# A change to a kernel

A Trainium2 kernel in raw Bass. Each change is traced through the code before it is run; then its result is given, and at the end why.

## The inputs

From the reference program:

~~~python
kernel_name = 'mk_adaln_ffn_d1_seqx_r8_919c57'
~~~

The reference program's inputs, by name, type and shape:

~~~text
x: float32 [16, 128, 128]
fside_Bx1x1024x16_0: float32 [16, 1, 128, 16]
cond_1024: float32 [16, 128]
L0_cond_W: float32 [128, 128]
L0_cond_fc_bias: float32 [128]
L0_ffn_gate_w: float32 [16, 128]
L0_ffn_up_w: float32 [16, 512, 128]
L0_ffn_up_b: float32 [16, 512]
L0_ffn_gw: float32 [16, 512, 128]
L0_ffn_gb: float32 [16, 512]
L0_ffn_down_w: float32 [16, 128, 512]
L0_ffn_down_b: float32 [16, 128]
L0_ffn_sh_gate_w: float32 [256, 128]
L0_ffn_sh_up_w: float32 [256, 128]
L0_ffn_sh_down_w: float32 [128, 256]
~~~

## The kernel

This version passes the check below. Parts that the changes do not touch are left out, as marked.

~~~python
from contextlib import ExitStack
import concourse.bass as bass
from concourse import mybir
ALU = mybir.AluOpType
ACT = mybir.ActivationFunctionType
AX_X = mybir.AxisListType.X
F32 = mybir.dt.float32
BF16 = mybir.dt.bfloat16
I32 = mybir.dt.int32
F32R = mybir.dt.float32r
F16 = mybir.dt.float16
I16 = mybir.dt.int16
P = 128
B = 16
T = B * P
R = 16
E = 16
CAP = T * 2 // E
CT = CAP // P
F = 512
FC = F // P
SH = 256
SC = SH // P
K = P // E
CH = T // K
HB = CH // P
ROW = P + E
UPPER = [4.0 ** (6 - n) for n in range(7)]
LOWER = [4.0 ** (7 - n) for n in range(8)]
STEPS = len(UPPER) + len(LOWER)
C_WT, C_COND, C_FCB = 0, 128, 144
C_FIRST = C_FCB + 1
C_GATE, C_ID, C_J, C_UNIT = C_FIRST, C_FIRST + 240, C_FIRST + 368, C_FIRST + 370
C_NEXT = C_UNIT + 3 * STEPS
C_N = C_NEXT + 3 * STEPS
WARM = 8
IN_STEPS = [0, 1, 2, 3, 4, 6, 7, 8, 9, 10, 11, 12, 13]
OUT_STEPS = [2, 3, 4, 5, 7, 8, 9, 10, 11, 12, 13, 14]
ROWS_STEPS = [1, 1, 2, 3, 4, 5, 10, 11]
ROWS_ORDER = [2, 1, 0, 3]
UPPER_STEP, LOWER_STEPS = 6, [1, 7]
GATE_AT = P - E
B_ONES, B_HALF, B_LOW, B_IOTA = 0, P, 2 * P, 3 * P
B_BLK = B_IOTA + P * B
B_NEG = B_BLK + E * B
B_N = B_NEG + E * B
V = 16
GROUPS = [(0, 1), (1, 1), (2, 2), (4, 4), (8, 4), (12, 4)]
AHEAD = 5
ROWS_N, Y_N, OWN = 8, 4, 9
S_G, S_U, S_D = 0, SH, 2 * SH
S_N = 3 * SH
G_G, G_U, G_GB, G_UB = 0, F, 2 * F, 2 * F + FC
G_N = 2 * F + 2 * FC
def moe_program(nc, xT, fsT, cf, cb, shw, wgu, wd, down_b, out):
    ctx = ExitStack()
    with ctx:
        def sb(name, shape, dt=F32):
            return ctx.enter_context(nc.sbuf_tensor(name, shape, dt))
        def sem(name):
            return ctx.enter_context(nc.semaphore(name))
        table = nc.dram_tensor("h_and_scores", (T, ROW), F32, kind="Internal").ap()
# ... lines 63 to 76 left out
        place = sb("place", [P, 1])
        coarse_at = sb("coarse_at", [P, 1])
        place4 = sb("place4", [P, 1])
        passed = sb("passed", [P, 3])
        coarse = sb("coarse", [P, CH], mybir.dt.uint16)
        fine = sb("fine", [P, CH], mybir.dt.uint16)
        higher = sb("higher", [P, CH], BF16)
        signs = sb("signs", [P, CH])
# ... lines 85 to 94 left out
        ident16 = sb("ident16", [P, P], F16)
        thr = sb("thr", [P, 1])
        place_of = sb("place_of", [P, CH], I16)
        high = sb("high", [P, B, E], I16)
        low = sb("low", [P, B, E], I16)
        digit = sb("digit", [P, V, E], I16)
        number = sb("number", [P, B, E], F16)
        spread_at = {n: sb(f"spread_at{n}", [V * n, n, V // 2], F16) for n in (1, 2, 4)}
        tile_at = {n: sb(f"tile_at{n}", [V * n, CT], F16) for n in (1, 2, 4)}
        high_is = [sb(f"high_is{i}", [P, B * V * 4], F16) for i in range(2)]
        low_is = sb("low_is", [P, B * V * 4], F16)
        numbered = [sb(f"numbered{i}", [P, B * V * 4], F16) for i in range(2)]
        spread = sb("spread", [V * 4, 4, V // 2, V], F16)
        idx = sb("idx", [P, E, CT], I32)
        sh_silu = [sb(f"sh_silu{i}", [P, SH]) for i in range(2)]
        sh_act = [sb(f"sh_act{i}", [P, SH]) for i in range(2)]
        first = sb("first", [P, B, P])
        rows = [sb(f"rows{i}", [P, CT, ROW]) for i in range(ROWS_N)]
# ... lines 113 to 115 left out
        w_hi = [sb(f"w_hi{i}", [P, 2 * F], F32R) for i in range(2)]
        w_lo = [sb(f"w_lo{i}", [P, 2 * F], F32R) for i in range(2)]
# ... lines 118 to 123 left out
        wgu_sb = [t[:] for t in wgu_own] + [t[:, 0:G_N] for t in flat] + [wgu_own[e][:] for e in range(2)]
        wd_sb = [t[:] for t in wd_own] + [t[:, G_N:G_N + F].rearrange("p (f o) -> p f o", o=P) for t in flat] + [
            wd_own[e][:] for e in range(2)]
        low_banks = ctx.enter_context(nc.psum_tensor("low_banks", [P, 4, 512], F32))
        high_banks = ctx.enter_context(nc.psum_tensor("high_banks", [P, 4, 512], F32))
        down_banks = low_banks[:, 1:3, :]
        bank = [low_banks[:, i, :] for i in range(4)] + [high_banks[:, i, :] for i in range(4)]
        WT = cf_sb[:, C_WT:C_WT + P]
# ... lines 132 to 136 left out
        halves = score[:].bitcast(mybir.dt.uint16).rearrange("p (c two) -> p c two", two=2)
        lower = cb_sb[:, B_LOW:B_LOW + P]
        from_one = cb_sb[:, B_IOTA:B_IOTA + V * E].rearrange("p (v e) -> p v e", e=E)
# ... lines 140 to 149 left out
        hrow_ready = sem("hrow_ready")
        logits_ready, score_ready, scoreT, hscore_ready = (
            sem("logits_ready"), sem("score_ready"), sem("scoreT"), sem("hscore_ready"))
        counted, counted_act, summed, cand_ready, fine_ready, coarse_ready, higher_ready = (
            sem("counted"), sem("counted_act"), sem("summed"), sem("cand_ready"), sem("fine_ready"),
            sem("coarse_ready"), sem("higher_ready"))
        sh_gu, sh_silu_ready, sh_act_ready, sh_down, first_ready = (
            sem("sh_gu"), sem("sh_silu_ready"), sem("sh_act_ready"), sem("sh_down"), sem("first_ready"))
        rank_counted, offs_ready, slot_ready, slotT, chain = (
# ... lines 159 to 161 left out
        tables_ready, numbered_ready, grid_ready = sem("tables_ready"), sem("numbered_ready"), sem("grid_ready")
        spread_ready, idx_summed, idx_ready = sem("spread_ready"), sem("idx_summed"), sem("idx_ready")
        gathered = [sem(f"gathered{i}") for i in range(ROWS_N)]
        scattered = [sem(f"scattered{i}") for i in range(Y_N)]
        xin_T, x_hi_ready, x_lo_ready = sem("xin_T"), sem("x_hi_ready"), sem("x_lo_ready")
        w_hi_ready, w_lo_ready = sem("w_hi_ready"), sem("w_lo_ready")
        gu_ready, silu_ready, act_ready = sem("gu_ready"), sem("silu_ready"), sem("act_ready")
        down_ready, y_read, y_done = sem("down_ready"), sem("y_read"), sem("y_done")
        def landed(e, slots, each=16):
            return (e // slots + 1) * each
        def by_block(t, size):
            return t[:, 0:B * V * size].rearrange("p (b v e) -> p b v e", b=B, e=size)
        def group_of(e):
            return [n for n, (at, size) in enumerate(GROUPS) if at <= e < at + size][0]
        def index_bank(n):
            return bank[5] if n == 1 else bank[0]
        def low_at(g):
            return 4 if g else 0
        sh_bank = [bank[1], bank[7]]
        rows_bank = [bank[5], bank[6], bank[2], bank[3]]
        def shared_behind(n, finish, start):
            if n in IN_STEPS:
                start(IN_STEPS.index(n))
            if n in OUT_STEPS:
                finish(OUT_STEPS.index(n))
        def load_fs(queue, n):
            queue.dma_start(fs_sb[32 * n:32 * n + R, :, :], fsT.rearrange("r (g n) o -> r g n o", n=4)[:, :, n, :]
                            ).then_inc(ld_fs[n], 16)
        block = ctx.enter_context(nc.Block())
        @block.sync
        def _(sp):
            for n in range(2):
                load_fs(sp, n)
            for g in range(4):
                sp.dma_start(xT_sb[:, 4 * g:4 * g + 4, :], xT[:, 4 * g:4 * g + 4, :]).then_inc(ld_x[g], 16)
                if g == 1:
                    sp.dma_start(cf_sb[:, C_FIRST:], cf[:, C_FIRST:]).then_inc(ld_cf, 16)
            sp.dma_start(cb_sb[:, 0:B_IOTA + V * E], cb[:, 0:B_IOTA + V * E]).then_inc(ld_cb, 16)
            sp.dma_start(cb_sb[:, B_IOTA + V * E:], cb[:, B_BLK:B_BLK + E * B]).then_inc(ld_cb, 16)
            sp.dma_start(sh_sb[:], shw).then_inc(ld_sh, 16)
            def load_weights(e):
                sp.dma_start(wgu_sb[e], wgu[e]).then_inc(ld_wgu[e], 16)
                sp.dma_start(wd_sb[e], wd[e]).then_inc(ld_wd[e], 16)
            for e in range(2):
                load_weights(e)
            sp.dma_start(db_sb[:], down_b.partition_broadcast(P)).then_inc(ld_db, 16)
            for e in range(2, OWN):
                load_weights(e)
            sp.wait_ge(y_ready, B)
            load_weights(OWN)
            sp.wait_ge(hrow_ready, 4)
            sp.wait_ge(hscore_ready, 1)
            trows = table.rearrange("(b p) c -> p b c", p=P)
            for n in range(2):
                sp.dma_start(trows[:, 8 * n:8 * n + 8, :], hrow[:, 8 * n:8 * n + 8, :]).then_inc(table_done[n], 16)
            orows = out.rearrange("b p c -> p b c")
            sp.wait_ge(first_ready, 8)
            sp.dma_start(orows[:, 0:8, :], first[:, 0:8, :]).then_inc(first_done[0], 16)
            for n in range(2):
                sp.wait_ge(table_done[n], 16)
            load_weights(OWN + 1)
            sp.wait_ge(first_ready, B)
            sp.dma_start(orows[:, 8:16, :], first[:, 8:16, :]).then_inc(first_done[1], 16)
            for e in range(OWN + 2, OWN + 4):
                load_weights(e)
            for n in range(2):
                sp.wait_ge(first_done[n], 16)
            load_weights(OWN + 4)
            for e in range(OWN + 5, E):
                sp.wait_ge(act_ready, (e - OWN - 4) * FC)
                sp.wait_ge(down_ready, e - OWN - 4)
                load_weights(e)
            for e in range(E - Y_N, E):
                sp.wait_ge(scattered[e % Y_N], landed(e, Y_N, 16 * CT))
        @block.tensor
        def _(pe):
            def keep_warm(n, to=bank[7]):
                for _ in range(n):
                    pe.matmul(to[:, :], nc.const_aps.tensor(1.0, [P, P], BF16),
                              nc.const_aps.tensor(1.0, [P, 512], BF16), start=True, stop=True)
            keep_warm(WARM)
            def low_rank(g):
                if g > 1:
                    pe.wait_ge(weff_ready, g)
                for n in range(4):
                    f = fs_sb[32 * n:32 * n + R, g, :]
                    mm = pe.matmul(bank[low_at(g) + n][:, g * P:(g + 1) * P], f, f, start=True, stop=True)
                mm.then_inc(lowrank_ready, 1)
            def project(g):
                pe.wait_ge(weff_ready, g + 1)
                pe.wait_ge(ld_x[g], 16)
                for b in range(4 * g, 4 * g + 4):
                    if g:
                        pe.wait_ge(h_ready, b - 3)
                    pe.matmul(bank[b % 4][:, g * P:(g + 1) * P], weff[:, b, :], xT_sb[:, b, :],
                              start=True, stop=True).then_inc(y_ready, 1)
# ... lines 258 to 266 left out
            def h_rows(g):
                for b in range(4 * g, 4 * g + 4):
                    tr = pe.transpose(rows_bank[g][:, b % 4 * P:(b % 4 + 1) * P], hT[:, b * P:(b + 1) * P], ident)
                tr.then_inc(hrow_T, 1)
# ... lines 271 to 284 left out
            def shared_in(t):
                if t > 1:
                    pe.wait_ge(sh_act_ready, t - 1)
                for c in range(2 * SC):
                    mm = pe.matmul(sh_bank[t % 2][:, c * P:(c + 1) * P], sh_sb[:, c * P:(c + 1) * P],
                                   hT[:, t * P:(t + 1) * P], start=True, stop=True)
                mm.then_inc(sh_gu, 1)
            def shared_out(t, chunks=range(SC)):
                if 0 in chunks:
                    if t:
                        pe.wait_ge(first_ready, t)
                    else:
                        pe.wait_ge(hrow_ready, 1)
                    pe.matmul(bank[2][:, 0:P], xT_sb[:, t, :], ident, start=True, stop=False)
                    pe.wait_ge(sh_act_ready, t + 1)
                for c in chunks:
                    mm = pe.matmul(bank[2][:, 0:P], sh_act[t % 2][:, c * P:(c + 1) * P],
                                   sh_sb[:, S_D + c * P:S_D + (c + 1) * P], start=False, stop=(c == SC - 1))
                if SC - 1 in chunks:
                    mm.then_inc(sh_down, 1)
            def sum_counts(n):
                pe.wait_ge(counted, n + 1)
                if n >= len(UPPER):
                    pe.wait_ge(higher_ready, 1)
                    pe.matmul(bank[0][:, 0:3], ones, cnt[:, 3:4].broadcast_to([P, 3]), start=True, stop=False)
                pe.matmul(bank[0][:, 0:2], ones, cnt[:, 0:2], start=n < len(UPPER), stop=n < len(UPPER))
                pe.wait_ge(counted_act, n + 1)
                pe.matmul(bank[0][:, 2:3], half, cnt[:, 2:3], start=n < len(UPPER), stop=True).then_inc(summed, 1)
# ... lines 313 to 341 left out
            def grid(n):
                pe.wait_ge(numbered_ready, n + 1)
                if n > 1:
                    pe.wait_ge(idx_ready, n if n > 2 else 1)
                size = GROUPS[n][1]
                for b in range(B):
                    at = slice(b * V * size, (b + 1) * V * size)
                    mm = pe.matmul(index_bank(n)[0:V * size, 0:V * size], high_is[n % 2][:, at], numbered[n % 2][:, at],
                                   start=(b == 0), stop=(b == B - 1))
                mm.then_inc(grid_ready, 1)
            def columns(n):
                size = GROUPS[n][1]
                pe.wait_ge(spread_ready, n + 1)
                for e in range(size):
                    mm = pe.matmul(index_bank(n)[:, 256 + CT * e:256 + CT * (e + 1)],
                                   spread[0:V * size, e].rearrange("k h v -> k (h v)"), tile_at[size][:],
                                   start=True, stop=True)
                mm.then_inc(idx_summed, 1)
            def transpose_rows(e):
                pe.wait_ge(gathered[e % ROWS_N], landed(e, ROWS_N, 16 * CT))
                if e:
                    pe.wait_ge(x_lo_ready, e)
                for c in range(CT):
                    tr = pe.transpose(bank[3][:, c * P:(c + 1) * P], rows[e % ROWS_N][:, c, 0:P], ident)
                tr.then_inc(xin_T, 1)
            def gate_up(e):
                p = e % 2
                pe.wait_ge(x_lo_ready, e + 1)
                pe.wait_ge(w_lo_ready, e * 2 + 2)
                for f in range(FC):
                    if e:
                        pe.wait_ge(act_ready, (e - 1) * FC + (f + 1))
                    for n in range(2):
                        w = slice(n * F + f * P, n * F + (f + 1) * P)
                        to = bank[4 + f][:, n * CAP:(n + 1) * CAP]
                        pe.matmul(to, w_hi[p][:, w], x_hi[p][:], start=True, stop=False)
                        pe.matmul(to, w_hi[p][:, w], x_lo[p][:], start=False, stop=False)
                        mm = pe.matmul(to, w_lo[p][:, w], x_hi[p][:], start=False, stop=True)
                    mm.then_inc(gu_ready, 1)
            def down(e):
                pe.wait_ge(ld_wd[e], 16)
                if e:
                    pe.wait_ge(y_read, e)
                for f in range(FC):
                    pe.wait_ge(act_ready, e * FC + (f + 1))
                    for c in range(CT):
                        mm = pe.matmul(down_banks[:, c, 0:P], act_sb[e % 2][:, f, c * P:(c + 1) * P],
                                       wd_sb[e][:, f, :], start=(f == 0), stop=(f == FC - 1))
                        if e == E - 1 and f == FC - 1:
                            mm.then_inc(down_ready, 1)
                if e < E - 1:
                    mm.then_inc(down_ready, 1)
            pe.wait_ge(tables_ready, 1)
            grid(0)
            columns(0)
            shared_out(14)
            grid(1)
            shared_out(15)
            columns(1)
            keep_warm(8)
            grid(2)
            columns(2)
            pe.wait_ge(first_ready, B)
            keep_warm(6)
            transpose_rows(0)
            for e in range(E):
                gate_up(e)
                if e < 3:
                    grid(e + 3)
                if e + 1 < E:
                    transpose_rows(e + 1)
                down(e)
                if e < 3:
                    columns(e + 3)
        @block.scalar
        def _(act):
            act.dma_start(cf_sb[:, 0:C_FIRST], cf[:, 0:C_FIRST]).then_inc(ld_wt, 16)
# ... lines 419 to 427 left out
            def upper_weights(e, n):
                if n == 0:
                    act.wait_ge(ld_wgu[e], 16)
                    if e >= 2:
                        act.wait_ge(gu_ready, (e - 1) * FC)
                act.activation(w_hi[e % 2][:, n * F:(n + 1) * F], wgu_sb[e][:, n * F:(n + 1) * F], ACT.Copy
                               ).then_inc(w_hi_ready, 1)
# ... lines 435 to 437 left out
            def count_third(n):
                act.wait_ge(cand_ready, n + 1)
                if n:
                    act.wait_ge(summed, n)
                if n == 1:
                    act.wait_ge(coarse_ready, 1)
                if n == len(UPPER):
                    act.wait_ge(fine_ready, 1)
                with nc.allow_low_precision(reason="integers up to 256"):
                    data = (coarse[:] if n else halves[:, :, 1]) if n < len(UPPER) else fine[:]
                    act.activation(signs[:], data, ACT.Sign,
                                   bias=cand[:, 2:3], accum_out=cnt[:, 2:3]).then_inc(counted_act, 1)
            def shared_read(t):
                act.wait_ge(sh_gu, t + 1)
                if t > 1:
                    act.wait_ge(sh_act_ready, t - 1)
                act.activation(sh_silu[t % 2][:], sh_bank[t % 2][:, 0:SH], ACT.Silu).then_inc(sh_silu_ready, 1)
            def shared_y(t):
                act.wait_ge(sh_down, t + 1)
                act.activation(first[:, t, :], bank[2][:, 0:P], ACT.Copy).then_inc(first_ready, 1)
            def copy_rows(g, blocks):
                act.wait_ge(hrow_T, 1 + ROWS_ORDER.index(g))
                return act.activation(hrow[:, 4 * g + blocks.start:4 * g + blocks.stop, 0:P],
                                      rows_bank[g][:, blocks.start * P:blocks.stop * P].rearrange(
                                          "p (b o) -> p b o", o=P), ACT.Copy)
            count_third(0)
            act.activation(coarse[:], halves[:, :, 1], ACT.Copy).then_inc(coarse_ready, 1)
            act.activation(spare[:, 1:2], warm[:, 0:1], ACT.Silu)
            upper_weights(0, 0)
            for n in range(1, STEPS):
                count_third(n)
                shared_behind(n - 1, shared_y, shared_read)
                for m in range(len(ROWS_STEPS)):
                    if ROWS_STEPS[m] == n:
                        part = copy_rows(ROWS_ORDER[m // 2], slice(m % 2 * 2, m % 2 * 2 + 2))
                        if m % 2:
                            part.then_inc(hrow_ready, 1)
                if n == UPPER_STEP:
                    upper_weights(0, 1)
                if n == 1:
                    act.wait_ge(scoreT, 1)
                    act.activation(hrow[:, :, P:ROW].rearrange("p (k h) e -> p h k e", h=HB),
                                   bank[4][:, 0:CH].rearrange("p (h k e) -> p h k e", h=HB, k=K), ACT.Copy
                                   ).then_inc(hscore_ready, 1)
            shared_behind(STEPS - 1, shared_y, shared_read)
            for n in range(2):
                upper_weights(1, n)
            shared_read(13)
            shared_y(12)
            shared_read(14)
# ... lines 488 to 491 left out
            def read_rows(e):
                act.wait_ge(gathered[e % ROWS_N], landed(e, ROWS_N, 16 * CT))
                act.activation(weight[e % 4][:], rows[e % ROWS_N][:, :, P + e], ACT.Copy)
                act.wait_ge(xin_T, e + 1)
                if e >= 2:
                    act.wait_ge(gu_ready, (e - 1) * FC)
                act.activation(x_hi[e % 2][:], bank[3][:, 0:CAP], ACT.Copy).then_inc(x_hi_ready, 1)
            def silus(e):
                for f in range(FC):
                    act.wait_ge(gu_ready, e * FC + (f + 1))
                    if e:
                        act.wait_ge(act_ready, (e - 1) * FC + (f + 1))
                    act.activation(silu[:, f, :], bank[4 + f][:, 0:CAP], ACT.Silu,
                                   bias=wgu_sb[e][:, G_GB + f:G_GB + f + 1]).then_inc(silu_ready, 1)
# ... lines 506 to 528 left out
        def _(pool):
            def gather(e, c):
                if c == 0:
                    pool.wait_ge(idx_ready, group_of(e) + 1)
                    if e >= ROWS_N:
                        pool.wait_ge(x_hi_ready, e - ROWS_N + 1)
                pool.indirect_dma_start(rows[e % ROWS_N][:, c, :], None, table,
                                        bass.IndirectOffsetOnAxis(ap=idx[:, e, c:c + 1], axis=0)
                                        ).then_inc(gathered[e % ROWS_N], 16)
            def scatter(e):
                if e:
                    pool.wait_ge(scattered[(e - 1) % Y_N], landed(e - 1, Y_N, 16 * CT))
                for c in range(CT):
                    if c == 0 or e == E - 1:
                        pool.wait_ge(y_done, e + 1 + c)
                    pool.indirect_dma_start(out.rearrange("b p c -> (b p) c"),
                                            bass.IndirectOffsetOnAxis(ap=idx[:, e, c:c + 1], axis=0),
                                            y_sb[e % Y_N][:, c, :], None, compute_op=ALU.add
                                            ).then_inc(scattered[e % Y_N], 16)
            for n in range(2):
                pool.wait_ge(table_done[n], 16)
            tiles = [(e, c) for e in range(E) for c in range(CT)]
            for e, c in tiles[:CT * AHEAD]:
                gather(e, c)
            for n in range(2):
                pool.wait_ge(first_done[n], 16)
            at = CT * AHEAD
            for e in range(E):
                scatter(e)
                ahead = 1 if e % 3 == 2 else 2
                for g, c in tiles[at:at + ahead]:
                    gather(g, c)
                at += ahead
        @block.vector
        def _(dve):
            linked = [0]
            def link(ins):
                linked[0] += 1
                ins.then_inc(chain, 1)
                dve.wait_ge(chain, linked[0])
# ... lines 569 to 582 left out
            link(dve.tensor_copy(cand[:], cf_sb[:, C_NEXT:C_NEXT + 3]))
            dve.engine_nop().then_inc(cand_ready, 1)
            dve.wait_ge(ld_cb, 32)
            dve.tensor_scalar(number[:], block_at, token, None, ALU.add)
            dve.tensor_scalar(digit[:], from_one, -1.0, None, ALU.add)
            for size in (1, 2, 4):
                half = V // 2 * size
                with nc.allow_low_precision(reason="zeros and ones"):
                    dve.tensor_reduce(tile_at[size][:], ident[0:V * size, 0:V * size].rearrange(
# ... lines 592 to 598 left out
            def shared_mul(t):
                dve.wait_ge(sh_silu_ready, t + 1)
                if t > 1:
                    dve.wait_ge(sh_down, t - 1)
                dve.tensor_tensor(sh_act[t % 2][:], sh_silu[t % 2][:], sh_bank[t % 2][:, SH:2 * SH], ALU.mult
                                  ).then_inc(sh_act_ready, 1)
            def lower_weights(e, n):
                dve.wait_ge(w_hi_ready, e * 2 + (n + 1))
                dve.tensor_tensor(w_lo[e % 2][:, n * F:(n + 1) * F], wgu_sb[e][:, n * F:(n + 1) * F],
                                  w_hi[e % 2][:, n * F:(n + 1) * F], ALU.subtract).then_inc(w_lo_ready, 1)
            dve.wait_ge(score_ready, 1)
            for n in range(STEPS):
                upper = n < len(UPPER)
                data = (coarse[:] if n else halves[:, :, 1]) if upper else fine[:]
                first_step = n in (0, len(UPPER))
                last_step = n in (len(UPPER) - 1, STEPS - 1)
                if n == 1:
                    dve.wait_ge(coarse_ready, 1)
                if n == len(UPPER):
                    dve.tensor_scalar(higher[:], coarse[:], coarse_at[:], None, ALU.is_gt, ALU.add,
                                      accum_out=cnt[:, 3:4]).then_inc(higher_ready, 1)
                for j in range(2):
                    c = dve.tensor_scalar(hits[:, j, :], data, cand[:, j:j + 1], -CH / 2, ALU.is_ge, ALU.add,
                                          accum_out=cnt[:, j:j + 1])
                c.then_inc(counted, 1)
                if not first_step:
                    link(dve.tensor_scalar(place4[:], place[:], 4.0, None, ALU.mult))
                if n in LOWER_STEPS:
                    m = LOWER_STEPS.index(n)
                    dve.wait_ge(w_hi_ready, 1)
                    part = dve.tensor_tensor(w_lo[0][:, m * CAP:(m + 1) * CAP], wgu_sb[0][:, m * CAP:(m + 1) * CAP],
                                             w_hi[0][:, m * CAP:(m + 1) * CAP], ALU.subtract)
                    if m:
                        part.then_inc(w_lo_ready, 1)
                if n - 2 in IN_STEPS:
                    shared_mul(IN_STEPS.index(n - 2))
                dve.wait_ge(summed, n + 1)
                link(dve.tensor_scalar(passed[:], bank[0][:, 0:3], float(CAP - T // 2),
                                       0.0 if first_step else place4[:], ALU.is_ge, ALU.add,
                                       accum_out=place[:]))
                if not last_step:
                    unit = C_UNIT + 3 * n
                    nxt = C_NEXT + 3 * (n + 1)
                    dve.scalar_tensor_tensor(cand[:], cf_sb[:, unit:unit + 3], place[:],
                                             cf_sb[:, nxt:nxt + 3], ALU.mult, ALU.add).then_inc(cand_ready, 1)
                    dve.wait_ge(cand_ready, n + 2)
                elif upper:
                    dve.scalar_tensor_tensor(fine[:], coarse[:], place[:], halves[:, :, 0], ALU.is_equal,
                                             ALU.mult).then_inc(fine_ready, 1)
                    dve.tensor_copy(coarse_at[:], place[:])
                    dve.tensor_copy(thr16[:, 1:2], place[:])
                    nxt = C_NEXT + 3 * (n + 1)
                    dve.tensor_copy(cand[:], cf_sb[:, nxt:nxt + 3]).then_inc(cand_ready, 1)
                    dve.wait_ge(cand_ready, n + 2)
            link(dve.tensor_copy(thr16[:, 0:1], place[:]))
# ... lines 654 to 661 left out
            link(dve.scalar_tensor_tensor(equal[:], ranks[:, 1, :], bank[0][:, 9:10], equal[:], ALU.add, ALU.mult))
            dve.tensor_tensor(slot[:], above[:], equal[:], ALU.add).then_inc(slot_ready, 1)
            shared_mul(13)
            dve.wait_ge(slotT, 1)
            link(dve.tensor_scalar(place_of[:], bank[3][:, 0:CH], -1.0, None, ALU.add))
            dve.tensor_scalar(high[:].rearrange("p b e -> p (b e)"), place_of[:], 4, None, ALU.logical_shift_right)
            link(dve.tensor_scalar(low[:].rearrange("p b e -> p (b e)"), place_of[:], V - 1, None, ALU.bitwise_and))
            def one_hots(n):
                at, size = GROUPS[n]
                here = slice(at, at + size)
                shape = [P, B, V, size]
                digits = digit[:, None, :, 0:size].broadcast_to(shape)
                if n:
                    dve.wait_ge(numbered_ready, n)
                if n > 1:
                    dve.wait_ge(grid_ready, n - 1)
                dve.tensor_tensor(by_block(high_is[n % 2], size), high[:, :, None, here].broadcast_to(shape), digits,
                                  ALU.is_equal)
                link(dve.tensor_tensor(by_block(low_is, size), low[:, :, None, here].broadcast_to(shape), digits,
                                       ALU.is_equal))
                dve.tensor_tensor(by_block(numbered[n % 2], size), by_block(low_is, size),
                                  number[:, :, None, here].broadcast_to(shape), ALU.mult).then_inc(numbered_ready, 1)
            def spread_grid(n):
                size = GROUPS[n][1]
                shape = [V * size, size, V // 2, V]
                dve.wait_ge(grid_ready, n + 1)
                if n:
                    dve.wait_ge(idx_summed, n)
                dve.tensor_tensor(spread[0:V * size, 0:size],
                                  index_bank(n)[0:V * size, 0:V * size].rearrange("k (v e) -> k e v", e=size)[
                                      :, :, None, :].broadcast_to(shape),
                                  spread_at[size][:, :, :, None].broadcast_to(shape), ALU.mult
                                  ).then_inc(spread_ready, 1)
            def indices(n):
                at, size = GROUPS[n]
                dve.wait_ge(idx_summed, n + 1)
                dve.tensor_copy(idx[:, at:at + size, :], index_bank(n)[:, 256:256 + CT * size].rearrange(
                    "p (e c) -> p e c", c=CT)).then_inc(idx_ready, 1)
            def gated(e):
                for f in range(FC):
                    dve.wait_ge(silu_ready, e * FC + (f + 1))
                    if e >= 2 and f == 0:
                        dve.wait_ge(down_ready, e - 1)
                    dve.scalar_tensor_tensor(act_sb[e % 2][:, f, :], bank[4 + f][:, CAP:2 * CAP],
                                             wgu_sb[e][:, G_UB + f:G_UB + f + 1], silu[:, f, :],
                                             ALU.add, ALU.mult).then_inc(act_ready, 1)
            def lower_rows(e):
                dve.wait_ge(x_hi_ready, e + 1)
                dve.tensor_tensor(x_lo[e % 2][:], bank[3][:, 0:CAP], x_hi[e % 2][:], ALU.subtract
                                  ).then_inc(x_lo_ready, 1)
            def biased(e):
                if e:
                    dve.wait_ge(y_done, e)
                if e < E - 1:
                    dve.wait_ge(down_ready, e + 1)
                    dve.tensor_tensor(y_raw[:], down_banks[:, :, 0:P],
                                      db_sb[:, e:e + 1, :].broadcast_to([P, CT, P]), ALU.add).then_inc(y_read, 1)
                    return
                for c in range(CT):
                    dve.wait_ge(down_ready, e + 1 + c)
                    dve.tensor_tensor(y_raw[:, c, :], down_banks[:, c, 0:P], db_sb[:, e, :], ALU.add
                                      ).then_inc(y_read, 1)
# ... lines 724 to 729 left out
            spread_grid(1)
            indices(1)
            one_hots(2)
            lower_weights(0, 1)
            spread_grid(2)
            indices(2)
            lower_weights(1, 0)
            dve.wait_ge(ld_db, 16)
            lower_rows(0)
            one_hots(3)
            for e in range(E):
                gated(e)
                if e < 3:
                    spread_grid(e + 3)
                if e + 1 < E:
                    lower_rows(e + 1)
                if e == 0:
                    lower_weights(1, 1)
                if e + 2 < E:
                    lower_weights(e + 2, 0)
                biased(e)
                if e < 3:
                    indices(e + 3)
                if e + 2 < E:
                    lower_weights(e + 2, 1)
                if e < 2:
                    one_hots(e + 4)
def kernel(x, fside_Bx1x1024x16_0, cond_1024, L0_cond_W, L0_cond_fc_bias, L0_ffn_gate_w, L0_ffn_up_w, L0_ffn_up_b,
           L0_ffn_gw, L0_ffn_gb, L0_ffn_down_w, L0_ffn_down_b, L0_ffn_sh_gate_w, L0_ffn_sh_up_w, L0_ffn_sh_down_w):
    import ml_dtypes
    import numpy as np
    import concourse.bacc as bacc
    from concourse.bass_utils import run_bass_kernel_spmd
    f32 = np.float32
    p = np.arange(P)
    cf = np.zeros((P, C_N), f32)
    cf[:, C_WT:C_WT + P] = np.transpose(L0_cond_W)
    cf[:, C_COND:C_COND + B] = np.transpose(cond_1024)
    cf[:, C_FCB] = L0_cond_fc_bias
    cf[:, C_GATE + GATE_AT:C_GATE + GATE_AT + E] = np.transpose(L0_ffn_gate_w)
    cf[:, C_ID:C_ID + P] = np.eye(P)
    cf[:, C_J] = p
    cf[:, C_J + 1] = -p
    for n in range(STEPS):
        unit = (UPPER + LOWER)[n]
        cf[:, C_UNIT + 3 * n:C_UNIT + 3 * n + 3] = unit, unit, -unit
        cf[:, C_NEXT + 3 * n:C_NEXT + 3 * n + 3] = unit, 2 * unit, 0.5 - 3 * unit
    cb = np.zeros((P, B_N), f32)
    same = p[:, None] % E == p[None, :] % E
    cb[:, B_ONES:B_ONES + P] = same
    cb[:, B_HALF:B_HALF + P] = 0.5 * same
    cb[:, B_LOW:B_LOW + P] = same & (p[:, None] // E < p[None, :] // E)
    cb[:, B_IOTA:B_IOTA + P * B] = np.repeat(p + 1, B)
    cb[:, B_BLK:B_BLK + E * B] = np.tile((P * np.arange(B)).reshape(K, HB).T.ravel(), E)
    cb[:, B_NEG:B_NEG + E * B] = -cb[:, B_BLK:B_BLK + E * B]
    cb = cb.astype(ml_dtypes.bfloat16)
    def down_layout(w):
        h = w.shape[-1]
        v = np.swapaxes(np.asarray(w), -1, -2)
        v = v.reshape(v.shape[:-2] + (h // P, P, P))
        return np.ascontiguousarray(np.moveaxis(v, -3, -2))
    def bias_layout(v):
        return np.moveaxis(np.asarray(v).reshape(E, FC, P), 1, 2)
    arrays = {
        "xT": np.ascontiguousarray(np.transpose(x, (2, 0, 1))),
        "fsT": np.ascontiguousarray(np.transpose(np.asarray(fside_Bx1x1024x16_0)[:, 0], (2, 0, 1))),
        "cf": cf,
        "cb": cb,
        "shw": np.concatenate([np.transpose(L0_ffn_sh_gate_w), np.transpose(L0_ffn_sh_up_w),
                               down_layout(L0_ffn_sh_down_w).reshape(P, SH)], axis=1),
        "wgu": np.concatenate([np.swapaxes(np.asarray(L0_ffn_gw), 1, 2), np.swapaxes(np.asarray(L0_ffn_up_w), 1, 2),
                               bias_layout(L0_ffn_gb), bias_layout(L0_ffn_up_b)], axis=2),
        "wd": down_layout(L0_ffn_down_w),
        "down_b": np.ascontiguousarray(L0_ffn_down_b),
    }
    nc = bacc.Bacc("TRN2", target_bir_lowering=False, num_devices=1)
    args = [nc.dram_tensor(f"in_{n}", a.shape, mybir.dt.from_np(a.dtype), kind="ExternalInput").ap()
            for n, a in arrays.items()]
    out = nc.dram_tensor("out_0", (B, P, P), F32, kind="ExternalOutput").ap()
    moe_program(nc, *args, out)
    r = run_bass_kernel_spmd(nc, [{f"in_{n}": a for n, a in arrays.items()}], core_ids=[0])
    return r.results[0]["out_0"]
~~~

## The check

Each version is built for the chip and then run in the instruction-level simulator with its race detector on. The run must end, and the outputs must be finite and agree with the reference within bounds. A version can fail by a data race, a semaphore race, a deadlock, NaN or inf, wrong values, a read of memory that it has not written, or a refusal by the build. The simulator fills memory that was never written with NaN and refuses most reads of bytes that still belong to an earlier tile.

## Change 1, to the kernel above

~~~diff
--- before.py
+++ after.py
@@ -38,14 +38,14 @@
 OUT_STEPS = [2, 3, 4, 5, 7, 8, 9, 10, 11, 12, 13, 14]
 ROWS_STEPS = [1, 1, 2, 3, 4, 5, 10, 11]
 ROWS_ORDER = [2, 1, 0, 3]
-UPPER_STEP, LOWER_STEPS = 6, [1, 7]
+UPPER_STEPS, LOWER_STEPS = [5, 6, 8, 9], [7, 8, 9, 10, 11, 12, 13, 14]
 GATE_AT = P - E
 B_ONES, B_HALF, B_LOW, B_IOTA = 0, P, 2 * P, 3 * P
 B_BLK = B_IOTA + P * B
 B_NEG = B_BLK + E * B
 B_N = B_NEG + E * B
 V = 16
-GROUPS = [(0, 1), (1, 1), (2, 2), (4, 4), (8, 4), (12, 4)]
+GROUPS = [(0, 1), (1, 1), (2, 2), (4, 2), (6, 2), (8, 4), (12, 4)]
 AHEAD = 5
 ROWS_N, Y_N, OWN = 8, 4, 9
 S_G, S_U, S_D = 0, SH, 2 * SH
@@ -78,7 +78,6 @@
         coarse_at = sb("coarse_at", [P, 1])
         place4 = sb("place4", [P, 1])
         passed = sb("passed", [P, 3])
-        coarse = sb("coarse", [P, CH], mybir.dt.uint16)
         fine = sb("fine", [P, CH], mybir.dt.uint16)
         higher = sb("higher", [P, CH], BF16)
         signs = sb("signs", [P, CH])
@@ -95,17 +94,17 @@
         ident16 = sb("ident16", [P, P], F16)
         thr = sb("thr", [P, 1])
         place_of = sb("place_of", [P, CH], I16)
-        high = sb("high", [P, B, E], I16)
-        low = sb("low", [P, B, E], I16)
+        digits_of = sb("digits_of", [P, 2 * B, E], I16)
         digit = sb("digit", [P, V, E], I16)
+        digit1 = sb("digit1", [P, V, 1], I16)
         number = sb("number", [P, B, E], F16)
         spread_at = {n: sb(f"spread_at{n}", [V * n, n, V // 2], F16) for n in (1, 2, 4)}
         tile_at = {n: sb(f"tile_at{n}", [V * n, CT], F16) for n in (1, 2, 4)}
-        high_is = [sb(f"high_is{i}", [P, B * V * 4], F16) for i in range(2)]
-        low_is = sb("low_is", [P, B * V * 4], F16)
+        digit_is = [sb(f"digit_is{i}", [P, 2 * B * V * 4], F16) for i in range(2)]
         numbered = [sb(f"numbered{i}", [P, B * V * 4], F16) for i in range(2)]
         spread = sb("spread", [V * 4, 4, V // 2, V], F16)
         idx = sb("idx", [P, E, CT], I32)
+        zero_idx = sb("zero_idx", [P, 1], I32)
         sh_silu = [sb(f"sh_silu{i}", [P, SH]) for i in range(2)]
         sh_act = [sb(f"sh_act{i}", [P, SH]) for i in range(2)]
         first = sb("first", [P, B, P])
@@ -150,9 +149,9 @@
         hrow_ready = sem("hrow_ready")
         logits_ready, score_ready, scoreT, hscore_ready = (
             sem("logits_ready"), sem("score_ready"), sem("scoreT"), sem("hscore_ready"))
-        counted, counted_act, summed, cand_ready, fine_ready, coarse_ready, higher_ready = (
+        counted, counted_act, summed, cand_ready, fine_ready, higher_ready = (
             sem("counted"), sem("counted_act"), sem("summed"), sem("cand_ready"), sem("fine_ready"),
-            sem("coarse_ready"), sem("higher_ready"))
+            sem("higher_ready"))
         sh_gu, sh_silu_ready, sh_act_ready, sh_down, first_ready = (
             sem("sh_gu"), sem("sh_silu_ready"), sem("sh_act_ready"), sem("sh_down"), sem("first_ready"))
         rank_counted, offs_ready, slot_ready, slotT, chain = (
@@ -164,13 +163,16 @@
         gathered = [sem(f"gathered{i}") for i in range(ROWS_N)]
         scattered = [sem(f"scattered{i}") for i in range(Y_N)]
         xin_T, x_hi_ready, x_lo_ready = sem("xin_T"), sem("x_hi_ready"), sem("x_lo_ready")
-        w_hi_ready, w_lo_ready = sem("w_hi_ready"), sem("w_lo_ready")
+        w_hi_ready, w_lo_ready, w_lo_first = sem("w_hi_ready"), sem("w_lo_ready"), sem("w_lo_first")
+        trial_done, zero_ready = sem("trial_done"), sem("zero_ready")
         gu_ready, silu_ready, act_ready = sem("gu_ready"), sem("silu_ready"), sem("act_ready")
         down_ready, y_read, y_done = sem("down_ready"), sem("y_read"), sem("y_done")
         def landed(e, slots, each=16):
             return (e // slots + 1) * each
         def by_block(t, size):
             return t[:, 0:B * V * size].rearrange("p (b v e) -> p b v e", b=B, e=size)
+        def by_digit(t, size):
+            return t[:, 0:2 * B * V * size].rearrange("p (d v e) -> p d v e", d=2 * B, e=size)
         def group_of(e):
             return [n for n, (at, size) in enumerate(GROUPS) if at <= e < at + size][0]
         def index_bank(n):
@@ -190,10 +192,11 @@
         block = ctx.enter_context(nc.Block())
         @block.sync
         def _(sp):
-            for n in range(2):
-                load_fs(sp, n)
             for g in range(4):
                 sp.dma_start(xT_sb[:, 4 * g:4 * g + 4, :], xT[:, 4 * g:4 * g + 4, :]).then_inc(ld_x[g], 16)
+                if g == 0:
+                    for n in range(2):
+                        load_fs(sp, n)
                 if g == 1:
                     sp.dma_start(cf_sb[:, C_FIRST:], cf[:, C_FIRST:]).then_inc(ld_cf, 16)
             sp.dma_start(cb_sb[:, 0:B_IOTA + V * E], cb[:, 0:B_IOTA + V * E]).then_inc(ld_cb, 16)
@@ -346,7 +349,7 @@
                 size = GROUPS[n][1]
                 for b in range(B):
                     at = slice(b * V * size, (b + 1) * V * size)
-                    mm = pe.matmul(index_bank(n)[0:V * size, 0:V * size], high_is[n % 2][:, at], numbered[n % 2][:, at],
+                    mm = pe.matmul(index_bank(n)[0:V * size, 0:V * size], digit_is[n % 2][:, at], numbered[n % 2][:, at],
                                    start=(b == 0), stop=(b == B - 1))
                 mm.then_inc(grid_ready, 1)
             def columns(n):
@@ -364,10 +367,13 @@
                 for c in range(CT):
                     tr = pe.transpose(bank[3][:, c * P:(c + 1) * P], rows[e % ROWS_N][:, c, 0:P], ident)
                 tr.then_inc(xin_T, 1)
-            def gate_up(e):
+            def gate_up(e, between=None):
                 p = e % 2
                 pe.wait_ge(x_lo_ready, e + 1)
-                pe.wait_ge(w_lo_ready, e * 2 + 2)
+                if e < 2:
+                    pe.wait_ge(w_lo_first, e * 2 + 2)
+                else:
+                    pe.wait_ge(w_lo_ready, e * 2 - 2)
                 for f in range(FC):
                     if e:
                         pe.wait_ge(act_ready, (e - 1) * FC + (f + 1))
@@ -378,6 +384,8 @@
                         pe.matmul(to, w_hi[p][:, w], x_lo[p][:], start=False, stop=False)
                         mm = pe.matmul(to, w_lo[p][:, w], x_hi[p][:], start=False, stop=True)
                     mm.then_inc(gu_ready, 1)
+                    if between is not None and f == 1:
+                        grid(between)
             def down(e):
                 pe.wait_ge(ld_wd[e], 16)
                 if e:
@@ -396,23 +404,22 @@
             columns(0)
             shared_out(14)
             grid(1)
+            columns(1)
             shared_out(15)
-            columns(1)
-            keep_warm(8)
+            pe.wait_ge(first_ready, B)
             grid(2)
             columns(2)
-            pe.wait_ge(first_ready, B)
-            keep_warm(6)
+            keep_warm(2)
             transpose_rows(0)
             for e in range(E):
-                gate_up(e)
-                if e < 3:
-                    grid(e + 3)
+                gate_up(e, 3 if e == 0 else None)
+                if e < 4:
+                    columns(e + 3)
                 if e + 1 < E:
                     transpose_rows(e + 1)
                 down(e)
                 if e < 3:
-                    columns(e + 3)
+                    grid(e + 4)
         @block.scalar
         def _(act):
             act.dma_start(cf_sb[:, 0:C_FIRST], cf[:, 0:C_FIRST]).then_inc(ld_wt, 16)
@@ -439,12 +446,10 @@
                 act.wait_ge(cand_ready, n + 1)
                 if n:
                     act.wait_ge(summed, n)
-                if n == 1:
-                    act.wait_ge(coarse_ready, 1)
                 if n == len(UPPER):
                     act.wait_ge(fine_ready, 1)
                 with nc.allow_low_precision(reason="integers up to 256"):
-                    data = (coarse[:] if n else halves[:, :, 1]) if n < len(UPPER) else fine[:]
+                    data = halves[:, :, 1] if n < len(UPPER) else fine[:]
                     act.activation(signs[:], data, ACT.Sign,
                                    bias=cand[:, 2:3], accum_out=cnt[:, 2:3]).then_inc(counted_act, 1)
             def shared_read(t):
@@ -461,9 +466,7 @@
                                       rows_bank[g][:, blocks.start * P:blocks.stop * P].rearrange(
                                           "p (b o) -> p b o", o=P), ACT.Copy)
             count_third(0)
-            act.activation(coarse[:], halves[:, :, 1], ACT.Copy).then_inc(coarse_ready, 1)
             act.activation(spare[:, 1:2], warm[:, 0:1], ACT.Silu)
-            upper_weights(0, 0)
             for n in range(1, STEPS):
                 count_third(n)
                 shared_behind(n - 1, shared_y, shared_read)
@@ -472,16 +475,15 @@
                         part = copy_rows(ROWS_ORDER[m // 2], slice(m % 2 * 2, m % 2 * 2 + 2))
                         if m % 2:
                             part.then_inc(hrow_ready, 1)
-                if n == UPPER_STEP:
-                    upper_weights(0, 1)
+                if n in UPPER_STEPS:
+                    m = UPPER_STEPS.index(n)
+                    upper_weights(m // 2, m % 2)
                 if n == 1:
                     act.wait_ge(scoreT, 1)
                     act.activation(hrow[:, :, P:ROW].rearrange("p (k h) e -> p h k e", h=HB),
                                    bank[4][:, 0:CH].rearrange("p (h k e) -> p h k e", h=HB, k=K), ACT.Copy
                                    ).then_inc(hscore_ready, 1)
             shared_behind(STEPS - 1, shared_y, shared_read)
-            for n in range(2):
-                upper_weights(1, n)
             shared_read(13)
             shared_y(12)
             shared_read(14)
@@ -545,8 +547,20 @@
                                             bass.IndirectOffsetOnAxis(ap=idx[:, e, c:c + 1], axis=0),
                                             y_sb[e % Y_N][:, c, :], None, compute_op=ALU.add
                                             ).then_inc(scattered[e % Y_N], 16)
+            pool.memset(zero_idx[:], 0).then_inc(zero_ready, 1)
+            pool.wait_ge(zero_ready, 1)
+            for m, n in enumerate(LOWER_STEPS):
+                w = slice(m % 4 * CAP, (m % 4 + 1) * CAP)
+                pool.wait_ge(w_hi_ready, m // 2 + 1)
+                pool.wait_ge(cand_ready, n + 1)
+                part = pool.tensor_tensor(w_lo[m // 4][:, w], wgu_sb[m // 4][:, w], w_hi[m // 4][:, w], ALU.subtract)
+                if m % 2:
+                    part.then_inc(w_lo_first, 1)
             for n in range(2):
                 pool.wait_ge(table_done[n], 16)
+            pool.indirect_dma_start(rows[ROWS_N - 1][:, 0, :], None, table,
+                                    bass.IndirectOffsetOnAxis(ap=zero_idx[:], axis=0)).then_inc(trial_done, 16)
+            pool.wait_ge(trial_done, 16)
             tiles = [(e, c) for e in range(E) for c in range(CT)]
             for e, c in tiles[:CT * AHEAD]:
                 gather(e, c)
@@ -555,7 +569,7 @@
             at = CT * AHEAD
             for e in range(E):
                 scatter(e)
-                ahead = 1 if e % 3 == 2 else 2
+                ahead = 2 if e < 10 else 1
                 for g, c in tiles[at:at + ahead]:
                     gather(g, c)
                 at += ahead
@@ -585,6 +599,7 @@
             dve.wait_ge(ld_cb, 32)
             dve.tensor_scalar(number[:], block_at, token, None, ALU.add)
             dve.tensor_scalar(digit[:], from_one, -1.0, None, ALU.add)
+            dve.tensor_scalar(digit1[:], from_one[:, :, 0:1], -1.0, None, ALU.add)
             for size in (1, 2, 4):
                 half = V // 2 * size
                 with nc.allow_low_precision(reason="zeros and ones"):
@@ -609,13 +624,11 @@
             dve.wait_ge(score_ready, 1)
             for n in range(STEPS):
                 upper = n < len(UPPER)
-                data = (coarse[:] if n else halves[:, :, 1]) if upper else fine[:]
+                data = halves[:, :, 1] if upper else fine[:]
                 first_step = n in (0, len(UPPER))
                 last_step = n in (len(UPPER) - 1, STEPS - 1)
-                if n == 1:
-                    dve.wait_ge(coarse_ready, 1)
                 if n == len(UPPER):
-                    dve.tensor_scalar(higher[:], coarse[:], coarse_at[:], None, ALU.is_gt, ALU.add,
+                    dve.tensor_scalar(higher[:], halves[:, :, 1], coarse_at[:], None, ALU.is_gt, ALU.add,
                                       accum_out=cnt[:, 3:4]).then_inc(higher_ready, 1)
                 for j in range(2):
                     c = dve.tensor_scalar(hits[:, j, :], data, cand[:, j:j + 1], -CH / 2, ALU.is_ge, ALU.add,
@@ -623,13 +636,6 @@
                 c.then_inc(counted, 1)
                 if not first_step:
                     link(dve.tensor_scalar(place4[:], place[:], 4.0, None, ALU.mult))
-                if n in LOWER_STEPS:
-                    m = LOWER_STEPS.index(n)
-                    dve.wait_ge(w_hi_ready, 1)
-                    part = dve.tensor_tensor(w_lo[0][:, m * CAP:(m + 1) * CAP], wgu_sb[0][:, m * CAP:(m + 1) * CAP],
-                                             w_hi[0][:, m * CAP:(m + 1) * CAP], ALU.subtract)
-                    if m:
-                        part.then_inc(w_lo_ready, 1)
                 if n - 2 in IN_STEPS:
                     shared_mul(IN_STEPS.index(n - 2))
                 dve.wait_ge(summed, n + 1)
@@ -643,7 +649,7 @@
                                              cf_sb[:, nxt:nxt + 3], ALU.mult, ALU.add).then_inc(cand_ready, 1)
                     dve.wait_ge(cand_ready, n + 2)
                 elif upper:
-                    dve.scalar_tensor_tensor(fine[:], coarse[:], place[:], halves[:, :, 0], ALU.is_equal,
+                    dve.scalar_tensor_tensor(fine[:], halves[:, :, 1], place[:], halves[:, :, 0], ALU.is_equal,
                                              ALU.mult).then_inc(fine_ready, 1)
                     dve.tensor_copy(coarse_at[:], place[:])
                     dve.tensor_copy(thr16[:, 1:2], place[:])
@@ -664,23 +670,22 @@
             shared_mul(13)
             dve.wait_ge(slotT, 1)
             link(dve.tensor_scalar(place_of[:], bank[3][:, 0:CH], -1.0, None, ALU.add))
-            dve.tensor_scalar(high[:].rearrange("p b e -> p (b e)"), place_of[:], 4, None, ALU.logical_shift_right)
-            link(dve.tensor_scalar(low[:].rearrange("p b e -> p (b e)"), place_of[:], V - 1, None, ALU.bitwise_and))
+            dve.tensor_scalar(digits_of[:, 0:B].rearrange("p b e -> p (b e)"), place_of[:], 4, None,
+                              ALU.logical_shift_right)
+            link(dve.tensor_scalar(digits_of[:, B:2 * B].rearrange("p b e -> p (b e)"), place_of[:], V - 1, None,
+                                   ALU.bitwise_and))
             def one_hots(n):
                 at, size = GROUPS[n]
                 here = slice(at, at + size)
-                shape = [P, B, V, size]
-                digits = digit[:, None, :, 0:size].broadcast_to(shape)
-                if n:
-                    dve.wait_ge(numbered_ready, n)
+                shape = [P, 2 * B, V, size]
+                digits = (digit1 if size == 1 else digit)[:, None, :, 0:size].broadcast_to(shape)
                 if n > 1:
                     dve.wait_ge(grid_ready, n - 1)
-                dve.tensor_tensor(by_block(high_is[n % 2], size), high[:, :, None, here].broadcast_to(shape), digits,
-                                  ALU.is_equal)
-                link(dve.tensor_tensor(by_block(low_is, size), low[:, :, None, here].broadcast_to(shape), digits,
-                                       ALU.is_equal))
-                dve.tensor_tensor(by_block(numbered[n % 2], size), by_block(low_is, size),
-                                  number[:, :, None, here].broadcast_to(shape), ALU.mult).then_inc(numbered_ready, 1)
+                link(dve.tensor_tensor(by_digit(digit_is[n % 2], size), digits_of[:, :, None, here].broadcast_to(shape),
+                                       digits, ALU.is_equal))
+                dve.tensor_tensor(by_block(numbered[n % 2], size), by_digit(digit_is[n % 2], size)[:, B:2 * B],
+                                  number[:, :, None, here].broadcast_to([P, B, V, size]), ALU.mult
+                                  ).then_inc(numbered_ready, 1)
             def spread_grid(n):
                 size = GROUPS[n][1]
                 shape = [V * size, size, V // 2, V]
@@ -697,8 +702,8 @@
                 dve.wait_ge(idx_summed, n + 1)
                 dve.tensor_copy(idx[:, at:at + size, :], index_bank(n)[:, 256:256 + CT * size].rearrange(
                     "p (e c) -> p e c", c=CT)).then_inc(idx_ready, 1)
-            def gated(e):
-                for f in range(FC):
+            def gated(e, chunks=range(FC)):
+                for f in chunks:
                     dve.wait_ge(silu_ready, e * FC + (f + 1))
                     if e >= 2 and f == 0:
                         dve.wait_ge(down_ready, e - 1)
@@ -730,30 +735,30 @@
             spread_grid(1)
             indices(1)
             one_hots(2)
-            lower_weights(0, 1)
             spread_grid(2)
             indices(2)
-            lower_weights(1, 0)
             dve.wait_ge(ld_db, 16)
             lower_rows(0)
             one_hots(3)
+            gated(0, range(2))
+            spread_grid(3)
+            gated(0, range(2, FC))
+            indices(3)
             for e in range(E):
-                gated(e)
-                if e < 3:
-                    spread_grid(e + 3)
+                if e:
+                    gated(e)
+                if 0 < e < 4:
+                    indices(e + 3)
                 if e + 1 < E:
                     lower_rows(e + 1)
-                if e == 0:
-                    lower_weights(1, 1)
                 if e + 2 < E:
                     lower_weights(e + 2, 0)
                 biased(e)
-                if e < 3:
-                    indices(e + 3)
                 if e + 2 < E:
                     lower_weights(e + 2, 1)
-                if e < 2:
+                if e < 3:
                     one_hots(e + 4)
+                    spread_grid(e + 4)
 def kernel(x, fside_Bx1x1024x16_0, cond_1024, L0_cond_W, L0_cond_fc_bias, L0_ffn_gate_w, L0_ffn_up_w, L0_ffn_up_b,
            L0_ffn_gw, L0_ffn_gb, L0_ffn_down_w, L0_ffn_down_b, L0_ffn_sh_gate_w, L0_ffn_sh_up_w, L0_ffn_sh_down_w):
     import ml_dtypes
~~~

### Trace

1. The diff, in order.
 - Constants: `UPPER_STEPS`, eight `LOWER_STEPS`, and `GROUPS` with seven entries, the 4-wide group at 4 split in two.
 - Buffers: `coarse`, `high`, `low`, `high_is` and `low_is` go. `digits_of`, `digit1`, `digit_is` and `zero_idx` come in.
 - Semaphores: `coarse_ready` goes. `w_lo_first`, `trial_done` and `zero_ready` come in.
 - Sync: the `fs` loads come after the first `xT` load.
 - PE: `grid` reads `digit_is`. `gate_up` waits differently and runs `grid(3)` inside expert 0. `columns(1)`, `grid`, `columns` and `keep_warm` move.
 - ACT: no `coarse` copy; `upper_weights` runs at steps 5, 6, 8, 9.
 - Pool: a memset, eight subtractions, a trial gather, and a new `ahead`.
 - DVE: counts read `halves`; the one-hots are merged; `gated` is split for expert 0; `indices` and `spread_grid` move.

2. Do the counts still see the same data? `coarse` was an ACT copy of `halves[:, :, 1]`, uint16 to uint16, and 16-bit integers are exact in fp32. The DVE and ACT count, `higher` and `fine` now read the source. Step 0 already read it in that strided form. `halves[:, :, 0]` was already read at step 6, so `score` lives until then; `higher` reads it one step later on the same engine. The `score` writer is in left-out lines; the printed DVE waits `score_ready` before the loop. The `coarse_ready` waits go with the only increment they had. Closed.

3. Pool subtractions: `w = slice(m % 4 * CAP, ...)`, CAP = 256, and `w_lo` is 1024 wide, so m = 0..3 fill expert 0 and m = 4..7 fill expert 1. The wait `w_hi_ready, m // 2 + 1` gives 1,1,2,2,3,3,4,4. ACT increments once per 512 columns in the order (0,0), (0,1), (1,0), (1,1). Slices m = 0,1 lie in the first half, m = 2,3 in the second. `wgu_sb[0]` and `[1]` have landed, since ACT waited `ld_wgu` before the increment.
 Does `cand_ready, n + 1` ever reach 15? The initial `engine_nop` gives 1, steps 0..5 give 6, step 6 gives 1, steps 7..13 give 7: 15 in all. With n = 14 the wait is exactly met.
 Operands are all SBUF, so the PSUM ban on GpSimd is not touched. The Trainium skill allows elementwise work there, only slower.

4. `w_lo_first` rises on m = 1, 3, 5, 7 to 4. `gate_up(0)` waits 2, `gate_up(1)` waits 4. Does the increment on m = 3 cover m = 2? The skill's GPSIMD page says an instruction completes when all eight cores' writes have drained, and the TensorE page says each Q7 queue is strict FIFO; every core finishes its share of m = 2 before m = 3. The page's warning concerns Pool instructions that read partitions of another core; these read no Pool output. Closed.

5. DVE's `w_lo_ready` now begins at expert 2. `gate_up(2)` waits 2, `gate_up(15)` waits 28. `lower_weights` runs for e + 2 = 2..15, two increments each: 28. `lower_weights(2, 0)` overwrites `w_lo[0]` after `w_hi_ready` 5, which ACT gives only after `gu_ready` 4, so `gate_up(0)` has read it. `wgu_own[0]` is reloaded for expert 14 after `act_ready` 4, which follows `gate_up(0)` and thus the Pool read.

6. One-hots: `digits_of` is [P, 32, 16]; `[:, 0:B]` flattens to 256, matching `place_of`. `by_digit` uses 32·16·size elements, at size 4 exactly 2048, the buffer's width. The first B blocks are the high digits, at offset b·V·size, as `grid` slices them. Blocks B..2B are the low digits, which feed `numbered`. `digit1` is written from `from_one[:, :, 0:1]` after `ld_cb` 32, long before its use and with linked instructions between. Access patterns keep three free dims.
 Is dropping the `numbered_ready` wait safe? It protected the single `low_is`. Now `digit_is[n % 2]` is last read by `numbered` and `grid` of n − 2, and `grid_ready, n - 1` covers both, as `grid(n-2)` waited for that `numbered_ready`. For n = 0, 1 the buffers are fresh. The read of `digit_is` follows a `link`.

7. PE before the experts: `grid(0)`, `columns(0)`, `shared_out(14)`, `grid(1)`, `columns(1)`, `shared_out(15)`. Could `columns(1)` block because DVE needs `shared_out(15)`? The lines 724 to 729 before `spread_grid(1)` are left out. The strongest `shared_mul` wait is t = 15 with `sh_down` 14, already met by blocks 0..13, and `sh_silu_ready` 16 needs only `sh_gu` 16 and `sh_act_ready` 14 besides ACT's earlier work. Nothing printed waits on `sh_down` 16 except `shared_y(15)`. Then `first_ready, B` comes from that, with no need of `grid(2)`. `keep_warm(2)` writes bank 7 after that wait, when `sh_bank[1]` is finished.

8. Expert 0. DVE: `indices(2)`, `lower_rows(0)`, `one_hots(3)` (needs `grid_ready` 2), `gated(0, range(2))`. PE: `gate_up(0)` f = 0, 1, then `grid(3)` with `numbered_ready` 4 and `idx_ready` 3, both given before `gated(0)`. Then f = 2, 3, which have no act wait. DVE `spread_grid(3)` takes `grid_ready` 4 and `idx_summed` 3; `gated(0, 2..3)`; `indices(3)` takes `idx_summed` 4 from `columns(3)`, which needs `spread_ready` 4. No cycle.
 Does `grid(3)` disturb gate-up sums? It uses bank 0; those use banks 4 to 7, and each chain is closed before it.

9. Middle trip: after `down(0)` PE runs `grid(4)`, needing `numbered_ready` 5 and `idx_ready` 4. DVE reaches `one_hots(4)` after `biased(0)`, which needs only `down(0)`. `spread_grid(4)` waits `grid_ready` 5 and `idx_summed` 4. At e = 1, `columns(4)` follows `gate_up(1)`; `indices(4)` follows `gated(1)` and precedes `lower_rows(2)`, as `columns(4)` precedes `transpose_rows(2)`. Last: `grid(6)` and `spread_grid(6)` at e = 2, `columns(6)` and `indices(6)` at e = 3. GROUPS ends at index 6.
 Bank 0: each `grid(n)` for n > 2 waits `idx_ready` n, after DVE read both grid and columns; `columns(n)` waits `spread_ready`. PE and DVE never meet there.

10. Gathers: ten tiles cover experts 0..4. Expert 4 is group 3 and needs `idx_ready` 4, given after `gate_up(0)`, while experts 0 to 3 were issued before it. Then expert 5 + e after `scatter(e)`: expert 6 after `scatter(1)` needs `idx_ready` 5, expert 8 after `scatter(3)` needs 6, expert 12 after `scatter(7)` needs 7 (given at e = 3). None needs a later scatter. For e = 0..9, 20 tiles reach 30; e = 10 and 11 add tiles 30 and 31. `transpose_rows(15)` occurs at PE e = 14, after `down(11)`. Slot reuse waits `x_hi_ready`, e.g. expert 8 waits 1.

11. Trial gather: `zero_idx` is written by the memset, `zero_ready` waited; the table is complete by `table_done`; it fills `rows[7][:, 0, :]`, 144 wide, and `trial_done` 16 is waited before any real gather. Index 0 is in bounds. Gather 7 comes later on the same queue. Closed.

12. Space: removed 512·3 + 2048 + 4096 = 7680 B; added 1024 + 32 + 8192 + 4 = 9252 B. Growth is under 2 KiB, and the total cannot be formed. The sync reorder changes no semaphore target.

13. Weighing: no fault was found. The riskiest new access is PE's `grid(3)` inside `gate_up(0)` against DVE on bank 0, closed by `pe.wait_ge(idx_ready, n if n > 2 else 1)`; next is Pool's writing `w_lo`, closed by `w_lo_first`. The remaining doubt is the left-out DVE and ACT order and the builder's view of a float32r result on Pool. The forecast is a pass.

Verdict before the run: it passes the check (chance of passing: 88 in 100).

### Result

The version passed the check. It also gave the right result on a Trainium2 chip.

## Why change 1 passed

A near version failed with a data race:

~~~text
RaceCondition: Single-core race (core 0)
READ(zero_idx) without proper synchronization with prior op WRITE(zero_idx) which is Pool instruction #5, but this READ is only synchronized with Pool instructions through #4.
Prior Instruction I-1952 :  PL Memset out=[dt.int32@zero_idx_set:[[1, 128], [1, 1]]] mode=Const constant=0 
Current Instruction I-1981 :  PL DMACopy out=[dt.float32@rows7_set:[[288, 128], [1, 144]]] in=[dt.float32@h_and_scores_set:[[144, 2048], [1, 144]], dt.int32@zero_idx_set:[[1, 128], [1, 1]], R[Pool_last_index_1979]] queue=qPoolDynamic mode=Copy oob_is_err=True cce_op=AluOpType.bypass single_packet=False ant_dge_precooked=False  update:S[trial_done]+=16
~~~

From that version to this one:

~~~diff
--- before.py
+++ after.py
@@ -165,5 +165,5 @@
         xin_T, x_hi_ready, x_lo_ready = sem("xin_T"), sem("x_hi_ready"), sem("x_lo_ready")
         w_hi_ready, w_lo_ready, w_lo_first = sem("w_hi_ready"), sem("w_lo_ready"), sem("w_lo_first")
-        trial_done = sem("trial_done")
+        trial_done, zero_ready = sem("trial_done"), sem("zero_ready")
         gu_ready, silu_ready, act_ready = sem("gu_ready"), sem("silu_ready"), sem("act_ready")
         down_ready, y_read, y_done = sem("down_ready"), sem("y_read"), sem("y_done")
@@ -548,5 +548,6 @@
                                             y_sb[e % Y_N][:, c, :], None, compute_op=ALU.add
                                             ).then_inc(scattered[e % Y_N], 16)
-            pool.memset(zero_idx[:], 0)
+            pool.memset(zero_idx[:], 0).then_inc(zero_ready, 1)
+            pool.wait_ge(zero_ready, 1)
             for m, n in enumerate(LOWER_STEPS):
                 w = slice(m % 4 * CAP, (m % 4 + 1) * CAP)
~~~

The place most easily broken is the trial gather's index. `pool.memset(zero_idx[:], 0).then_inc(zero_ready, 1)` writes it, and `pool.indirect_dma_start(rows[ROWS_N - 1][:, 0, :], None, table, ...)` reads it from the same engine's queue. Program order on Pool does not show that the memset's write has landed. `pool.wait_ge(zero_ready, 1)` does, because the increment sits on the memset itself.

The near version had a bare `pool.memset(zero_idx[:], 0)`. Its message names the pair: the write is I-1952, Memset, Pool instruction #5; the read is I-1981, the DMACopy that updates `trial_done`, synchronized with Pool only through #4. Neither the later waits on `w_hi_ready`, `cand_ready` and `table_done` nor the eight subtractions between ordered that read after the memset.

The rule comes from the message, and the GPSIMD page agrees: completion gates whatever waits on the instruction's semaphore. The other new Pool results are handed on the same way: `part.then_inc(w_lo_first, 1)` on each odd slice, with `pe.wait_ge(w_lo_first, e * 2 + 2)` before the matmuls. The index pipeline is held by `idx_ready`, `grid_ready` and `idx_summed`.

The trace in hindsight. The forecast was right. Step 11 decided it: it names `zero_ready` as the wait between the memset and the trial gather, the line the near version lacked. Its order is right, though step 13 ranks `grid(3)` on bank 0 as riskiest and leaves this access out.

Recounted: `cand_ready` 15, `w_lo_first` 4, `w_lo_ready` 28, gather tiles 32, buffers 7680 B removed and 9252 B added all hold. 

Step 7 rested on left-out lines before `spread_grid(1)`; step 2 on the unseen writer of `score`. The run settles both for this program, and the doubt over a float32r result on Pool: the build accepted it, and the chip gave the right result.

To carry over. When a Pool memset fills the index tile of a later indirect DMA on the same queue, check that the memset or a later Pool compute instruction carries an increment which Pool waits for before issuing that DMA, or that an explicit drain stands between them; waits on other engines' semaphores in between need not cover it.
